# A change to a kernel

A Trainium2 kernel in raw Bass. Each change is traced through the code before it is run; then its result is given, and at the end why.

## The inputs

From the reference program:

~~~python
kernel_name = 'mk_cond_resid_d4_seqx_r4_e9d981'
~~~

The reference program's inputs, by name, type and shape:

~~~text
x: float32 [8, 256, 512]
cond_2048: float32 [8, 512]
L0_cond_b: float32 [512]
L1_cond_coupling: float32 [512, 512]
L1_cond_bias: float32 [512]
L2_cond_Wq: float32 [16, 256, 16]
L2_cond_Wk: float32 [16, 256, 16]
L2_cond_Wv: float32 [16, 256, 16]
L2_cond_Wo: float32 [256, 256]
L3_cond_W_emb: float32 [512, 1024]
L3_cond_b_emb: float32 [1024]
L3_cond_g_norm: float32 [512]
L3_cond_W_qkv: float32 [512, 1536]
L3_cond_g_q: float32 [32]
L3_cond_g_k: float32 [32]
L3_cond_W_out: float32 [512, 512]
~~~

## The kernel

This version passes the check below. Parts that the changes do not touch are left out, as marked.

~~~python
from contextlib import ExitStack
import concourse.bass as bass
from concourse import mybir
F32 = mybir.dt.float32
F16 = mybir.dt.float16
I32 = mybir.dt.int32
ALU = mybir.AluOpType
ACT = mybir.ActivationFunctionType
AX = mybir.AxisListType
RMAX = bass.bass_isa.ReduceOp.max
P = 128
DT = 0.01
H = DT / 2
EPSILON, ALPHA, BETA, CLAMP = 0.08, 0.7, 0.8, 20.0
SHIFT = ALPHA / BETA
RMS_EPS = 1e-6
BIG = 3.0e38
class Signal:
    def __init__(self, sem, per, base=0):
        self.sem, self.per, self.base, self.n = sem, per, base, 0
    def by(self, ins):
        self.n += 1
        ins.then_inc(self.sem, 1)
        return self.n
    def wait(self, eng, turn, n):
        eng.wait_ge(self.sem, turn * self.per + (self.base + n))
def build(nc, x, cond, L0_b, coupling, L1_bias, Wq, Wk, Wv, Wo, W_emb, b_emb, g_norm, W_qkv, g_q, g_k,
          W_out, out):
    B, T, D = x.shape
    TAPS = cond.shape[0]
    C = D // P
    TC = T // P
    CB = C * B
    HEADS, DK = Wq.shape[0], Wq.shape[2]
    DH = g_q.shape[0]
    NH = D // DH
    HPC = P // DH
# ... lines 38 to 40 left out
    with ExitStack() as ctx:
        def sb(name, shape, dt=F32):
            return ctx.enter_context(nc.sbuf_tensor(name, shape, dt))
        def sem(name):
            return ctx.enter_context(nc.semaphore(name))
# ... lines 46 to 48 left out
        c_hi = sb("c_hi", [P, C, D], F16)
        c_lo = sb("c_lo", [P, C, D], F16)
# ... lines 51 to 68 left out
        ebits = sb("ebits", [P, 2], I32)
        pow2 = sb("pow2", [P, 2])
        cs = sb("consts", [P, 10])
        bounds = sb("bounds", [P, 4])
        gains = sb("gains", [P, HPC + 1])
        of_head = sb("of_head", [P, HPC])
        Z = [sb(f"stage{k}_qp", [P, 2 * CB]) for k in range(4)]
        tanh_hl = sb("tanh_hl", [P, C, 2 * B], F16)
        tanh_f = sb("tanh_f", [P, CB])
        qsq = sb("qsq", [P, CB])
        yv = sb("q_minus_beta_p", [P, CB])
        wv_ = sb("linear_part", [P, CB])
        cub = sb("cubic_part", [P, CB])
        q_hd = sb("q_plus_drive", [P, CB])
        q_hd2 = sb("half_q_plus_drive", [P, CB])
        acc_hd = sb("acc_q_drive", [P, CB])
        acc = sb("acc_qp", [P, 2 * CB])
        acc_d = sb("acc_plus_drive", [P, CB])
        beta_p = sb("minus_beta_p", [P, CB])
        q3 = sb("q3_sum", [P, CB])
        qv = sb("q_unclipped", [P, CB])
        p3 = sb("p3_sum", [P, CB])
        q4h = sb("stage3_half_q", [P, CB])
        prod = sb("prod", [P, TAPS * CB])
        half = sb("half_sum", [P, 4 * CB])
# ... lines 94 to 139 left out
        rden3 = sb("rden3", [P, TC, NH])
        xl = [e2[:, j] for j in range(4)]
        bank = [ctx.enter_context(nc.psum_tensor(f"bank{i}", [P, 512], F32)) for i in range(5)]
        psC = ctx.enter_context(nc.psum_tensor("psC", [P, 4, 256], F32))
        bank += [psC[:, 0:2, :].rearrange("p a b -> p (a b)"), psC[:, 2:4, :].rearrange("p a b -> p (a b)")]
        bank.append(ctx.enter_context(nc.psum_tensor("bank7", [P, 512], F32)))
        psS = psC[:, 0:3, 0:CB]
        s_ld = sem("weights_loaded")
        s_lc = sem("coupling_loaded")
        s_lr = sem("rows_loaded")
# ... lines 150 to 160 left out
        s_const = sem("consts_ready")
        s_chi = sem("c_hi_ready")
        s_emb = sem("emb_products")
        s_prm = sem("params_ready")
# ... lines 165 to 168 left out
        s_xe = [sem(f"x_evacuated{j}") for j in range(2)]
        s_pad = sem("pad_cleared")
        s_drv = sem("drive_ready")
        s_q = [sem(f"stage{k}_q_ready") for k in range(4)]
        s_hi = [sem(f"stage{k}_tanh_hi") for k in range(4)]
        s_tf = [sem(f"stage{k}_tanh_f") for k in range(4)]
        s_sq = [sem(f"stage{k}_q_squared") for k in range(4)]
        s_lo = [sem(f"stage{k}_tanh_lo") for k in range(4)]
        s_mm = [sem(f"stage{k}_coupling") for k in range(4)]
        s_pv = sem("p_bounded_above")
        s_qv = sem("q_bounded_above")
        s_clip = sem("q_clipped")
        s_p0 = sem("stage0_p")
        s_p = [None] + [sem(f"stage{k}_p") for k in range(1, 4)]
        s_y = [sem(f"stage{k}_y") for k in range(4)]
        s_acc = sem("stage2_acc")
        s_accd = sem("acc_for_stage3")
        s_hd = [sem("stage0_q_plus_drive"), None, None, sem("stage3_acc_plus_drive")]
        s_w = [sem(f"stage{k}_linear") for k in range(4)]
        s_b = [sem(f"stage{k}_addend") for k in range(4)]
        s_tr = sem("trace_done")
        s_vm = sem("v_bound_parts_ready")
        s_vs = sem("v_scale_ready")
        s_vma = sem("v_bound_parts_all")
        block = ctx.enter_context(nc.Block())
        def r8(a):
            return a.rearrange("p (c b) -> p c b", b=B)
        def signal(name, per):
            return Signal(sem(name), per, 1)
        def tail_signals():
            return dict(
# ... lines 200 to 218 left out
        S = tail_signals()
        MAX_ROW, KEY_SCORES, WEIGHTED, HEAD_TURNED, L2_OUT = 0, (2, 4), 6, 8, 10
        @block.sync
        def _(sp):
            for signal_ in (s_xt, *s_xe, *(one_.sem for one_ in S.values())):
                sp.sem_inc(signal_, 1)
            sp.dma_start(coup, coupling.rearrange("(c p) m -> p c m", p=P)).then_inc(s_lc, 16)
            one = lambda a: a.rearrange("(o d) -> o d", o=1)
            sp.dma_start(rows[0:B, :], cond).then_inc(s_lr, 16)
# ... lines 228 to 230 left out
            for r, v in ((13, g_q), (14, g_k)):
                sp.dma_start(rows[r:r + 1, :].rearrange("o (h d) -> o h d", d=DH),
                             one(v).unsqueeze(1).to_broadcast([1, NH, DH])).then_inc(s_lr, 16)
            with sp.Fori(0, B // 2) as i:
                for j in range(4):
# ... lines 236 to 246 left out
            def masks(f):
                S["st"].wait(sp, f, 0)
                row = cond[bass.ds(f, 1), :]
                sp.dma_start(hmask[:], row.to_broadcast([DK, D])).then_inc(S["hm"].sem, 16)
                sp.dma_start(k2t[32:33, :], row).then_inc(S["hm"].sem, 16)
            def store(b):
                for tc in range(TC):
                    S["res"].wait(sp, b, tc + 1)
                    sp.dma_start(out[bass.ds(b, 1), tc * P:(tc + 1) * P, :].rearrange("o t d -> (o t) d"),
                                 res[:, tc]).then_inc(S["stored"].sem, 16)
# ... lines 257 to 309 left out
            def batch_params(f):
                S["xnt"].wait(pool, f, 0)
                S["h2"].wait(pool, f, 0)
                S["par"].by(g.tensor_copy(par[:], params[:, bass.ds(f, 1), :].rearrange("p o c -> p (o c)")))
            def x3_rms(f):
                S["ms"].wait(pool, f, 1)
                S["r3"].by(g.tensor_tensor(r3[:], ms3[:], halves[:, 0:TC], ALU.pow))
            def back(b):
                S["x3"].wait(pool, b, 2)
                S["rs"].wait(pool, b, 0)
                S["keep"].by(g.tensor_tensor(x3k, x3, ones[:].unsqueeze(2).to_broadcast([P, TC, D]), ALU.mult))
                for i in range(4):
                    S["hm3"].wait(pool, b, i + 1)
                    S["hr"].by(g.tensor_tensor(hr[:, i], hms[:, i], halves[:], ALU.pow))
# ... lines 324 to 331 left out
        def _(act):
            a = nc.scalar
            with act.Fori(0, B // 2) as i:
                for j in (1, 3):
# ... lines 336 to 339 left out
                    a.copy(dst[:, bass.ds(bb, 1)].rearrange("p o c t -> p (o c) t"),
                           bank[j][:].rearrange("p (c t) -> p c t", c=C)).then_inc(s_xe[1], 1)
            a.preload_act_table(ACT.Tanh)
            act.wait_ge(s_const, 1)
            scale = []
            for j in range(3):
                reg = act.alloc_register(f"tanh_scale{j}")
                act.reg_load(reg, cs[0:1, j:j + 1].bitcast(I32))
                scale.append(reg)
            with act.Fori(0, T) as t:
                step = act.snap(t + 1)
                for k in range(4):
                    src, s = ((q3[:], scale[2]), (Z[1][:, 0:CB], scale[0]), (Z[2][:, 0:CB], scale[0]),
                              (q4h[:], scale[1]))[k]
                    act.wait_ge(s_q[k], step)
                    a.activation(tanh_hl[:, :, 0:B], r8(src), ACT.Tanh, scale=s).then_inc(s_hi[k], 1)
                    a.activation(tanh_f[:], src, ACT.Tanh, scale=s).then_inc(s_tf[k], 1)
                    if k == 0:
                        act.wait_ge(s_clip, step)
                        a.activation(qsq[:], Z[0][:, 0:CB], ACT.Square, scale=scale[0]).then_inc(s_sq[0], 1)
                        a.activation(trace[:, bass.ds(t * CB, CB)], Z[0][:, 0:CB], ACT.Copy)
                    else:
                        a.activation(qsq[:], src, ACT.Square, scale=s).then_inc(s_sq[k], 1)
            act.wait_ge(s_clip, T + 1)
            a.activation(trace[:, T * CB:(T + 1) * CB], Z[0][:, 0:CB], ACT.Copy).then_inc(s_tr, 1)
            a.preload_act_table(ACT.Exp)
            act.wait_ge(s_vs, 1)
            def x2_first(f):
                S["xtr"].wait(act, f, 1)
                S["x3"].wait(act, f, 0)
                S["x2"].by(a.copy(x2[:, 0], bank[6][:]))
            def queries_values(f):
                S["proj"].wait(act, f, 1)
                S["st"].wait(act, f, 0)
                S["qkv2"].by(a.activation(q2t[0:DK, :], bank[6][0:DK, :], ACT.Copy, scale=SCALE2))
                S["proj"].wait(act, f, 2)
                S["pv"].wait(act, f, 0)
                S["qkv2"].by(a.copy(v2[:, :, 0:DK], bank[7][:, 0:C * DK].rearrange("p (c k) -> p c k", c=C)))
            def max_row(f):
                S["mt"].wait(act, f, 1)
                S["mrow"].by(a.copy(q2t[64:65, :], bank[6][0:1, :]))
            def key_exps(f, n):
                for kc in (2 * n, 2 * n + 1):
                    S["st"].wait(act, f, kc + 1)
                    S["e2"].by(a.activation(e2[:, kc], bank[6 + kc % 2][:], ACT.Exp))
            def head_turned(f):
                S["h2t"].wait(act, f, 1)
                S["h2e"].by(a.copy(head2t[:], bank[7][0:DK, :]))
            def x3_squares(f):
                S["xnp"].wait(act, f, 0)
                for tc in range(TC):
                    S["x3"].wait(act, f, tc + 1)
                    S["ss"].by(a.activation(x3n[:, tc], x3[:, tc], ACT.Square, accum_out=ss3[:, tc:tc + 1]))
            def normed_turned(f, b):
                S["par"].wait(act, f, 1)
                if b is not None:
                    S["qkv"].wait(act, b, 6)
                for dc in range(C):
                    if dc % 2 == 0:
                        S["xnp"].wait(act, f, dc // 2 + 1)
                    S["xnt"].by(a.activation(xnt[:, dc], bank[6 + dc // 2][:, (dc % 2) * T:(dc % 2 + 1) * T],
                                             ACT.Identity, bias=par[:, 8 + dc:9 + dc], scale=par[:, 4 + dc:5 + dc]))
            def back(b, f):
                def squares(i):
                    S["qkv"].wait(act, b, i // 2 * 3 + i % 2 + 1)
                    if i >= 2:
                        S["hs"].wait(act, b, i - 1)
                    S["sqr"].by(a.activation(sqs[i % 2][:], bank[i // 2 * 3 + i % 2][:], ACT.Square))
                def values(tc):
                    S["qkv"].wait(act, b, tc * 3 + 3)
                    S["pv3"].wait(act, b, 0)
                    S["v3"].by(a.activation(v3h[:, tc], bank[tc * 3 + 2][:], ACT.Copy, scale=vscale[:, 0:1]))
# ... lines 412 to 428 left out
                def exps(h):
                    S["m3"].wait(act, b, h + 1)
                    if h >= 2:
                        S["et"].wait(act, b, h - 1)
                    for tc in range(TC):
                        e = a.activation(e3[h % 2][:, tc], bank[h % 2][:, tc * T:(tc + 1) * T], ACT.Exp,
                                         bias=negmax3[:, h % 2, tc:tc + 1],
                                         accum_out=den3[:, tc, h:h + 1])
                    S["e3"].by(e)
# ... lines 438 to 473 left out
        def _(pe):
# ... lines 475 to 496 left out
            for n in range(2 * C):
                for c in range(C):
                    ins = mm(bank[4][:, 64 + n * B:64 + (n + 1) * B], wemb[:, c, n * P:(n + 1) * P], cols[:, c, 0:B],
                             start=(c == 0), stop=(c == C - 1))
            ins.then_inc(s_emb, 1)
            pe.wait_ge(s_fold, 1)
            for c in range(2):
                ins = mm(bank[7][0:DK, 0:T], fold[:], wo2[:, c], start=(c == 0), stop=(c == 1))
            ins.then_inc(s_wos, 1)
            pe.wait_ge(s_chi, 2)
            with pe.Fori(0, T) as t:
                step = pe.snap(t + 1)
                for k in range(4):
                    pe.wait_ge(s_hi[k], step)
                    for kc in range(C):
                        for m in range(C):
                            mm(psC[:, 0, m * B:(m + 1) * B], c_lo[:, kc, m * P:(m + 1) * P], tanh_hl[:, kc, 0:B],
                               start=(kc == 0 and m == 0), stop=False, skip_group_check=True)
                    pe.wait_ge(s_lo[k], step)
                    for m in range(C):
                        for kc in range(C):
                            ins = mm(psC[:, 0:2, m * B:(m + 1) * B], c_hi[:, kc, m * P:(m + 1) * P],
                                     tanh_hl[:, kc, :].rearrange("p (s b) -> p s b", s=2),
                                     start=False, stop=(kc == C - 1 and m == C - 1), skip_group_check=True)
                    ins.then_inc(s_mm[k], 1)
            pe.wait_ge(s_q[0], T + 1)
            def x2_turns(f):
                S["xnt"].wait(pe, f, 0)
                S["x2t"].wait(pe, f, 5)
                for tc in range(TC):
                    for c in range(C):
                        ins = tr(bank[6 + tc][:, c * P:(c + 1) * P], x2t[:, c, tc * P:(tc + 1) * P], ident[:])
                    S["xtr"].by(ins)
            def projections(f):
                S["x2"].wait(pe, f, 2)
                for tc in range(TC):
                    ins = mm(bank[6][:], wqk2[:, tc], x2[:, tc], start=(tc == 0), stop=(tc == TC - 1))
                S["proj"].by(ins)
                for c in range(C):
                    for tc in range(TC):
                        ins = mm(bank[7][:, c * DK:(c + 1) * DK], x2[:, tc, c * P:(c + 1) * P], wv2[:, tc],
                                 start=(tc == 0), stop=(tc == TC - 1))
                S["proj"].by(ins)
            def query_scores(f, n):
                if n == 0:
                    S["qkv2"].wait(pe, f, 2)
                    S["kk"].wait(pe, f, 1)
                    S["hm_done"].wait(pe, f, 2)
                for qc in (2 * n, 2 * n + 1):
                    if qc >= 2:
                        S["mx"].wait(pe, f, qc - 1)
                    S["sc"].by(mm(bank[6 + qc % 2][:], q2t[0:64, qc * P:(qc + 1) * P], k2t[0:64, :], start=True,
                                  stop=True))
            def max_row(f):
                S["mx"].wait(pe, f, 4)
                for qc in range(C):
                    ins = tr(bank[6][0:1, qc * P:(qc + 1) * P], negmax2[:, qc:qc + 1], ident[:])
                S["mt"].by(ins)
            def key_scores(f, n):
                if n == 0:
                    S["mrow"].wait(pe, f, 1)
                for kc in (2 * n, 2 * n + 1):
                    if kc >= 2:
                        S["e2"].wait(pe, f, kc - 1)
                    S["st"].by(mm(bank[6 + kc % 2][:], k2t[0:65, kc * P:(kc + 1) * P], q2t[0:65, :], start=True,
                                  stop=True))
            def weighted_values(f):
                S["e2"].wait(pe, f, 4)
                for qc in range(C):
                    for kc in range(C):
                        ins = mm(bank[6][:, qc * 17:(qc + 1) * 17], e2[:, kc, qc * P:(qc + 1) * P], v2[:, kc],
                                 start=(kc == 0), stop=(kc == C - 1))
                S["pv"].by(ins)
            def head_turned(f):
                S["h2"].wait(pe, f, 3)
                for qc in range(C):
                    ins = tr(bank[7][0:DK, qc * P:(qc + 1) * P], head2[:, qc], ident[:])
                S["h2t"].by(ins)
            def l2_out(f):
                S["h2e"].wait(pe, f, 1)
                for tc in range(TC):
                    S["o2"].by(mm(bank[6 + tc][:], wo_sum[:, tc * P:(tc + 1) * P], head2t[:], start=True, stop=True))
            def normed_turns(f):
                for dc in range(C):
                    for tc in range(TC):
                        S["x3n"].wait(pe, f, tc + 1)
                        ins = tr(bank[6 + dc // 2][:, (dc % 2) * T + tc * P:(dc % 2) * T + (tc + 1) * P],
                                 x3n[:, tc, dc * P:(dc + 1) * P], ident[:])
                    if dc % 2:
                        S["xnp"].by(ins)
            def back(b, f):
                def qkv(m):
                    tc, j = m // 3, m % 3
                    for dc in range(C):
                        ins = mm(bank[m][:], xnt[:, dc, tc * P:(tc + 1) * P], wqkv[:, dc, j * D:(j + 1) * D],
                                 start=(dc == 0), stop=(dc == C - 1))
                    S["qkv"].by(ins)
                def qk_turns(i):
                    S["qkn"].wait(pe, b, i + 1)
                    if i == 2:
                        S["v3l"].wait(pe, b, 1)
                    for c in range(C):
                        ins = tr(bank[i // 2 * 3 + i % 2][:, c * P:(c + 1) * P], qkn[i % 2][:, c * P:(c + 1) * P],
                                 ident[:])
                    S["qkp"].by(ins)
# ... lines 602 to 624 left out
                def scores(h):
                    c = h // HPC
                    if h >= 2:
                        S["e3"].wait(pe, b, h - 1)
                    for tc in range(TC):
                        ins = mm(bank[h % 2][:, tc * T:(tc + 1) * T], qth[h % HPC][:, c, tc * P:(tc + 1) * P],
                                 kt[:, c, :], start=True, stop=True)
                    S["s3"].by(ins)
                def turn(h):
                    S["e3"].wait(pe, b, h + 1)
                    if h >= 2:
                        S["etl"].wait(pe, b, h - 1)
                        S["eth"].wait(pe, b, h - 1)
                    for kc in range(TC):
                        for tc in range(TC):
                            ins = tr(bank[2 + h % 2][:, kc * T + tc * P:kc * T + (tc + 1) * P],
                                     e3[h % 2][:, tc, kc * P:(kc + 1) * P], ident[:])
                    S["et"].by(ins)
                def pv(h):
                    S["etl"].wait(pe, b, h + 1)
                    for tc in range(TC):
                        for n, (kc, e, vv) in enumerate((kc, e, vv) for e, vv in
                                                        ((e3t_lo, v3h), (e3t_hi, v3l), (e3t_hi, v3h))
                                                        for kc in range(TC)):
                            ins = mm(bank[4 + tc][:, h * DH:(h + 1) * DH], e[h % 2][:, kc, tc * P:(tc + 1) * P],
                                     vv[:, kc, h * DH:(h + 1) * DH], start=(n == 0), stop=(n == 3 * TC - 1))
                    S["pv3"].by(ins)
# ... lines 652 to 703 left out
        def _(dve):
            v = nc.vector
            STT = v.scalar_tensor_tensor
            chain = [0]
            def link(ins):
                chain[0] += 1
                ins.then_inc(s_vec0, 1)
                dve.wait_ge(s_vec0, chain[0])
            dve.wait_ge(s_lc, 16)
            v.tensor_reduce(cmax[:, 0:1], coup.rearrange("p c m -> p (c m)"), AX.X, ALU.max,
                            apply_absolute_value=True).then_inc(s_cm, 1)
            dve.wait_ge(s_colp, 1)
            v.tensor_copy(cols[:].rearrange("p c r -> p (c r)"), bank[4][:, 0:64]).then_inc(s_cols, 1)
# ... lines 717 to 723 left out
            for n, (src, f) in enumerate(((two_e, 2.0 ** -14), (two_e, 2.0 ** -13), (two_e, 2.0 ** -14 / 3),
# ... lines 725 to 727 left out
                                          (two_e, 2.0 ** -14 / H))):
                v.tensor_scalar(cs[:, n:n + 1], src, f, None, ALU.mult)
            link(v.tensor_scalar(pow2[:, 1:2], two_me, 2.0 ** 14, None, ALU.mult))
            v.tensor_copy(taps[:].rearrange("p k (c b) -> p k c b", b=B),
                          cols[:, :, 0:TAPS].rearrange("p c k -> p k c").unsqueeze(3).to_broadcast([P, TAPS, C, B]))
            link(v.tensor_scalar(neg_bias[:], cols[:, :, 9], -1.0, SHIFT, ALU.mult, ALU.add))
            link(v.tensor_tensor(cmaxb[:], cols[:, :, 8], neg_bias[:], ALU.subtract))
            v.tensor_copy(r8(conv_bias[:]), cmaxb[:].unsqueeze(2).to_broadcast([P, C, B]))
            v.tensor_copy(h_sigma[:], cs[:, 3:4].to_broadcast([P, CB])).then_inc(s_par, 1)
            v.memset(bounds[:, 0:1], BIG)
            v.memset(bounds[:, 1:2], -BIG)
            v.memset(bounds[:, 2:3], BIG)
            link(v.memset(bounds[:, 3:4], -BIG))
            link(v.tensor_scalar(r8(Z[0][:, 0:CB]), cols[:, :, 0:B], pow2[:, 1:2], None, ALU.mult))
            v.tensor_scalar(q3[:], Z[0][:, 0:CB], 3.0, None, ALU.mult)
            link(v.tensor_scalar(p3[:], Z[0][:, 0:CB], cs[:, 8:9], None, ALU.add))
            link(v.tensor_scalar(p3[:], p3[:], 3.0, None, ALU.mult))
            link(v.tensor_reduce(of_head[:], ident[:].rearrange("p (r j) -> p r j", j=DH), AX.X, ALU.add))
            link(v.tensor_scalar(gains[:, HPC:HPC + 1], cols[:, 0, 14:15], SCALE3, None, ALU.mult))
            link(v.tensor_scalar(gains[:, 0:HPC], of_head[:], cols[:, 0, 13:14], None, ALU.mult))
            v.tensor_reduce(fold[:], ident[:].rearrange("p (a j) -> p j a", j=DK), AX.X, ALU.add).then_inc(s_fold, 1)
            with dve.Fori(0, B // 2) as i:
                for j in (0, 2):
# ... lines 751 to 756 left out
            for mc in range(C):
# ... lines 758 to 760 left out
                ins = v.tensor_tensor(c_lo[:, mc], coup_t[:, mc], c_hi[:, mc], ALU.subtract)
            ins.then_inc(s_chi, 1)
            dve.wait_ge(s_emb, 1)
            emb = bank[4][:, 64:64 + 2 * CB].rearrange("p (n b) -> p n b", b=B)
# ... lines 765 to 768 left out
            link(v.tensor_tensor(pr[:, 4:8], emb[:, 0:4], bc(11), ALU.add))
            link(v.tensor_scalar(pr[:, 4:8], pr[:, 4:8], 1.0, None, ALU.add))
            v.tensor_tensor(pr[:, 4:8], pr[:, 4:8], bc(10), ALU.mult).then_inc(s_prm, 1)
            dve.wait_ge(s_prm, 1)
            dve.wait_ge(s_ld, 16 * 7)
            v.tensor_reduce(vmax[:, 0:1], params[:, :, 4:12], AX.XY, ALU.max,
                            apply_absolute_value=True)
            link(v.tensor_reduce(wvmax[:], wqkv[:, :, 2 * D:3 * D], AX.X, ALU.max, apply_absolute_value=True))
            v.tensor_reduce(vmax[:, 1:2], wvmax[:], AX.X, ALU.max).then_inc(s_vm, 1)
            dve.wait_ge(s_wos, 1)
            link(v.tensor_copy(wo_sum[:], bank[7][0:DK, 0:T]))
            v.tensor_scalar(q3[:], Z[0][:, 0:CB], 3.0, None, ALU.mult).then_inc(s_chi, 1)
            v.tensor_scalar(cs[:, 9:10], two_e, 2.0 ** -14 / H, None, ALU.mult).then_inc(s_const, 1)
            dve.wait_ge(s_chi, 2)
            dve.wait_ge(s_const, 1)
            v.tensor_copy(yv[:], q3[:]).then_inc(s_q[0], 1)
            def reduced(k, step):
                dve.wait_ge(s_b[k], step)
                dve.wait_ge(s_mm[k], step)
                v.tensor_reduce((Z[1][:, 0:CB], Z[2][:, 0:CB], q4h[:], q3[:])[k], psS.rearrange("p s c -> p c s"),
                                AX.X, ALU.add).then_inc(s_q[(k + 1) % 4], 1)
            def clip_q(step):
                v.tensor_scalar(p3[:], p3[:], 1.0 / 3.0, bounds[:, 2:3], ALU.mult, ALU.min).then_inc(s_pv, 1)
                dve.wait_ge(s_q[0], step)
                v.tensor_scalar(qv[:], q3[:], 1.0 / 3.0, bounds[:, 0:1], ALU.mult, ALU.min).then_inc(s_qv, 1)
                dve.wait_ge(s_qv, step)
                v.tensor_scalar(Z[0][:, 0:CB], qv[:], bounds[:, 1:2], None, ALU.max).then_inc(s_clip, 1)
            def addend(k, step, dr):
                q, p = Z[k][:, 0:CB], Z[k][:, CB:2 * CB]
                if k in (1, 2):
                    dve.wait_ge(s_q[k], step)
                    STT(yv[:], p, -BETA, q, ALU.mult, ALU.add).then_inc(s_y[k], 1)
                    if k == 1:
                        v.tensor_tensor(acc[:], Z[1][:], Z[0][:], ALU.subtract)
                    else:
                        STT(acc[:], Z[2][:], 2.0, acc[:], ALU.mult, ALU.add).then_inc(s_acc, 1)
                if k == 3:
                    dve.wait_ge(s_q[3], step)
                    dve.wait_ge(s_accd, step)
                    STT(acc_hd[:], q4h[:], 2.0, acc_d[:], ALU.mult, ALU.add).then_inc(s_hd[3], 1)
                    STT(yv[:], q4h[:], 2.0, beta_p[:], ALU.mult, ALU.add).then_inc(s_y[3], 1)
                dve.wait_ge(s_tf[k], step)
                v.tensor_tensor(tanh_hl[:, :, B:2 * B], r8(tanh_f[:]), tanh_hl[:, :, 0:B],
                                ALU.subtract).then_inc(s_lo[k], 1)
                if k == 0:
                    dve.wait_ge(s_pv, step)
                    v.tensor_scalar(Z[0][:, CB:2 * CB], p3[:], bounds[:, 3:4], None, ALU.max).then_inc(s_p0, 1)
                    dve.wait_ge(s_clip, step)
                    dve.wait_ge(s_drv, step)
                    v.tensor_tensor(q_hd[:], dr, q, ALU.add).then_inc(s_hd[0], 1)
                    dve.wait_ge(s_p0, step)
                    STT(yv[:], p, -BETA, q, ALU.mult, ALU.add).then_inc(s_y[0], 1)
                dve.wait_ge(s_sq[k], step)
                STT(cub[:], qsq[:], 3.0, q if k < 3 else q4h[:], ALU.subtract, ALU.mult)
                if k == 0:
                    dve.wait_ge(s_hd[0], step)
                if k == 3:
                    dve.wait_ge(s_hd[3], step)
                STT(wv_[:], p, -H, (q_hd, q_hd, q_hd2, acc_hd)[k][:], ALU.mult, ALU.add).then_inc(s_w[k], 1)
                dve.wait_ge(s_y[k], step)
                if k < 3:
                    STT(Z[k + 1][:, CB:2 * CB], yv[:], (1, 1, 2)[k] * H * EPSILON, Z[0][:, CB:2 * CB],
                        ALU.mult, ALU.add).then_inc(s_p[k + 1], 1)
                else:
                    STT(p3[:], yv[:], H * EPSILON, acc[:, CB:2 * CB], ALU.mult, ALU.add)
                dve.wait_ge(s_w[k], step)
                STT(psC[:, 2, 0:CB], cub[:], -(1, 1, 1, 2)[k] * H / 3, wv_[:], ALU.mult,
                    ALU.add).then_inc(s_b[k], 1)
                if k == 0:
                    STT(q_hd2[:], q, 0.5, dr, ALU.mult, ALU.add)
                if k == 1:
                    v.tensor_copy(bounds[:], cs[:, 4:8])
                if k == 2:
                    dve.wait_ge(s_p[3], step)
                    v.tensor_scalar(beta_p[:], Z[3][:, CB:2 * CB], -BETA, None, ALU.mult)
                    dve.wait_ge(s_acc, step)
                    v.tensor_tensor(acc_d[:], dr, acc[:, 0:CB], ALU.add)
                    v.tensor_tensor(acc[:, CB:2 * CB], Z[3][:, CB:2 * CB], acc[:, CB:2 * CB],
                                    ALU.add).then_inc(s_accd, 1)
            def stages(step, dr):
                clip_q(step)
                for k in range(3):
                    addend(k, step, dr)
                    reduced(k, step)
                addend(3, step, dr)
            stages(1, drive[:, 0])
            with dve.Fori(0, T - 1) as t:
                step = dve.snap(t + 1)
                after = dve.snap(t + 2)
                reduced(3, step)
                stages(after, drive[:, bass.ds(t + 1, 1), :].rearrange("p o c -> p (o c)"))
            reduced(3, T)
            clip_q(T + 1)
            dve.wait_ge(s_vma, 2)
            link(v.tensor_scalar(vscale[:, 1:2], vmax[:, 2:3], (D ** 0.5 + 1) * 1.01 * D, vmax[:, 3:4], ALU.mult,
                                 ALU.mult))
            link(v.tensor_scalar(vscale[:, 1:2], vscale[:, 1:2], 2.0 ** -100, 2.0 ** 100, ALU.max, ALU.min))
            link(v.tensor_scalar(vbits[:, 0:1], vscale[:, 1:2].bitcast(I32), 0x7F800000, None, ALU.bitwise_and))
            link(v.tensor_scalar(vbits[:, 1:2], vbits[:, 0:1], -1.0, float(254 << 23), ALU.mult, ALU.add))
            v.tensor_scalar(vscale[:, 0:1], vbits[:, 1:2].bitcast(F32), 2.0 ** 14, None,
                            ALU.mult).then_inc(s_vs, 1)
# ... lines 870 to 885 left out
            def x2_second(f):
                S["xtr"].wait(dve, f, 2)
                S["x2"].by(v.tensor_copy(x2[:, 1], bank[7][:]))
            def keys(f):
                S["proj"].wait(dve, f, 1)
                S["qkv2"].wait(dve, f, 1)
                S["hm"].wait(dve, f, 32)
                S["kk"].by(v.tensor_tensor(k2t[0:DK, :], bank[6][32:32 + DK, :], hmask[:], ALU.mult))
            def query_maxima(f, n):
                for qc in (2 * n, 2 * n + 1):
                    S["sc"].wait(dve, f, qc + 1)
                    S["mx"].by(v.tensor_reduce(negmax2[:, qc:qc + 1], bank[6 + qc % 2][:], AX.X, ALU.max, negate=True))
            def head(f):
                S["pv"].wait(dve, f, 1)
                O = bank[6][:, 0:C * 17].rearrange("p (c k) -> p c k", k=17)
                S["h2"].by(v.reciprocal(rden2[:], O[:, :, DK]))
                S["par"].wait(dve, f, 1)
                S["h2"].wait(dve, f, 1)
                S["h2"].by(v.tensor_tensor(rmask2[:], rden2[:], par[:, 0:C], ALU.mult))
                S["h2"].wait(dve, f, 2)
                S["h2"].by(v.tensor_tensor(head2[:], O[:, :, 0:DK], rmask2[:].unsqueeze(2).to_broadcast([P, C, DK]),
                                           ALU.mult))
            def x3_sum(f):
                S["keep"].wait(dve, f, 0)
                for tc in range(TC):
                    S["o2"].wait(dve, f, tc + 1)
                    S["x3"].by(v.tensor_tensor(x3[:, tc], bank[6 + tc][:], x2[:, tc], ALU.add))
            def x3_mean(f):
                S["ss"].wait(dve, f, 2)
                S["ms"].by(v.tensor_scalar(ms3[:], ss3[:], 1.0 / D, RMS_EPS, ALU.mult, ALU.add))
            def x3_normed(f):
                S["r3"].wait(dve, f, 1)
                S["xnp"].wait(dve, f, 0)
                for tc in range(TC):
                    S["x3n"].by(v.tensor_scalar(x3n[:, tc], x3[:, tc], r3[:, tc:tc + 1], None, ALU.mult))
            def back(b, f):
                def head_queries(tc):
                    S["qkt"].wait(dve, b, 3 * tc + 2)
                    for r in (2, 3):
                        S["qkt2"].by(v.tensor_scalar(qth[r][:, :, tc * P:(tc + 1) * P],
                                                     bank[tc * 3][:].rearrange("p (c t) -> p c t", c=C),
                                                     gains[:, r:r + 1], None, ALU.mult))
                def normed(i):
                    S["sqr"].wait(dve, b, i + 1)
                    S["hs"].by(v.tensor_reduce(hss[:, i], sqs[i % 2][:].rearrange("p (h d) -> p h d", d=DH), AX.X, ALU.add))
                    S["hs"].wait(dve, b, i + 1)
                    S["hm3"].by(v.tensor_scalar(hms[:, i], hss[:, i], 1.0 / DH, RMS_EPS, ALU.mult, ALU.add))
                    S["hr"].wait(dve, b, i + 1)
                    if i >= 2:
                        S["qkp"].wait(dve, b, i - 1)
                    S["qkn"].by(v.tensor_tensor(qkn[i % 2][:].rearrange("p (h d) -> p h d", d=DH),
                                                bank[i // 2 * 3 + i % 2][:].rearrange("p (h d) -> p h d", d=DH),
                                                hr[:, i].unsqueeze(2).to_broadcast([P, NH, DH]), ALU.mult))
                def values_low(tc):
                    S["v3"].wait(dve, b, tc + 1)
                    S["v3l"].by(STT(v3l[:, tc], bank[tc * 3 + 2][:], vscale[:, 0:1], v3h[:, tc], ALU.mult,
                                    ALU.subtract))
# ... lines 943 to 959 left out
                def maxima(h):
                    S["s3"].wait(dve, b, h + 1)
                    S["m3"].by(v.tensor_reduce(negmax3[:, h % 2], bank[h % 2][:].rearrange("p (q k) -> p q k", k=T),
                                               AX.X, ALU.max, negate=True))
# ... lines 964 to 1015 left out
_INS = ["x", "cond_2048", "L0_cond_b", "L1_cond_coupling", "L1_cond_bias", "L2_cond_Wq", "L2_cond_Wk", "L2_cond_Wv",
        "L2_cond_Wo", "L3_cond_W_emb", "L3_cond_b_emb", "L3_cond_g_norm", "L3_cond_W_qkv", "L3_cond_g_q",
        "L3_cond_g_k", "L3_cond_W_out"]
def kernel(**inputs):
# ... lines 1020 to 1025 left out
    for name in _INS:
        a = np.ascontiguousarray(inputs[name])
        arrays[f"in_{name}"] = a
        args.append(nc.dram_tensor(f"in_{name}", a.shape, mybir.dt.from_np(a.dtype), kind="ExternalInput").ap())
    args.append(nc.dram_tensor("out", inputs["x"].shape, mybir.dt.float32, kind="ExternalOutput").ap())
# ... lines 1031 to 1034 left out
~~~

## The check

Each version is built for the chip and then run in the instruction-level simulator with its race detector on. The run must end, and the outputs must be finite and agree with the reference within bounds. A version can fail by a data race, a semaphore race, a deadlock, NaN or inf, wrong values, a read of memory that it has not written, or a refusal by the build. The simulator fills memory that was never written with NaN and refuses most reads of bytes that still belong to an earlier tile. The race detector takes semaphore waits and drains, with what follows from them, as order. Queue order serves between TensorE's matmuls and transposes, except in the row-tile case below; on another engine it does not order a compute instruction's write after an earlier compute instruction's read, whatever the distance. It also counts as data races, when nothing orders them, two engines on one PSUM bank and 32-partition quadrant, reads included; two matmuls from different row tiles of one tiling mode into one bank and quadrant; and two Pool instructions in which different Q7 cores both read or both write the same 16 partitions, the cores being counted from each operand's start partition. A wait on an engine's compute instruction covers its earlier compute instructions. Most reads of SBUF or PSUM bytes last written under another tensor's name are refused, padding included.

## Change 1, to the kernel above

~~~diff
--- before.py
+++ after.py
@@ -69,7 +69,8 @@
         ebits = sb("ebits", [P, 2], I32)
         pow2 = sb("pow2", [P, 2])
         cs = sb("consts", [P, 10])
-        bounds = sb("bounds", [P, 4])
+        upper = sb("upper_qp", [P, 2 * CB])
+        lower = sb("lower_qp", [P, 2 * CB])
         gains = sb("gains", [P, HPC + 1])
         of_head = sb("of_head", [P, HPC])
         Z = [sb(f"stage{k}_qp", [P, 2 * CB]) for k in range(4)]
@@ -81,13 +82,12 @@
         cub = sb("cubic_part", [P, CB])
         q_hd = sb("q_plus_drive", [P, CB])
         q_hd2 = sb("half_q_plus_drive", [P, CB])
-        acc_hd = sb("acc_q_drive", [P, CB])
+        acc_hd = sb("sum_but_slope_3", [P, CB])
         acc = sb("acc_qp", [P, 2 * CB])
         acc_d = sb("acc_plus_drive", [P, CB])
-        beta_p = sb("minus_beta_p", [P, CB])
-        q3 = sb("q3_sum", [P, CB])
-        qv = sb("q_unclipped", [P, CB])
-        p3 = sb("p3_sum", [P, CB])
+        sum3 = sb("qp_times_3", [P, 2 * CB])
+        q3, p3 = sum3[:, 0:CB], sum3[:, CB:2 * CB]
+        unclipped = sb("unclipped_qp", [P, 2 * CB])
         q4h = sb("stage3_half_q", [P, CB])
         prod = sb("prod", [P, TAPS * CB])
         half = sb("half_sum", [P, 4 * CB])
@@ -140,10 +140,12 @@
         rden3 = sb("rden3", [P, TC, NH])
         xl = [e2[:, j] for j in range(4)]
         bank = [ctx.enter_context(nc.psum_tensor(f"bank{i}", [P, 512], F32)) for i in range(5)]
-        psC = ctx.enter_context(nc.psum_tensor("psC", [P, 4, 256], F32))
-        bank += [psC[:, 0:2, :].rearrange("p a b -> p (a b)"), psC[:, 2:4, :].rearrange("p a b -> p (a b)")]
-        bank.append(ctx.enter_context(nc.psum_tensor("bank7", [P, 512], F32)))
-        psS = psC[:, 0:3, 0:CB]
+        psC = ctx.enter_context(nc.psum_tensor("psC", [P, 6, 256], F32))
+        bank += [psC[:, 2 * i:2 * i + 2, :].rearrange("p a b -> p (a b)") for i in range(3)]
+        HALF = CB // 2
+        CH = C // 2
+        ps_half = [psC[:, 0:3, 0:HALF], psC[:, 3:6, 0:HALF]]
+        ps_prod = [psC[:, 0:2, 0:HALF], psC[:, 4:6, 0:HALF]]
         s_ld = sem("weights_loaded")
         s_lc = sem("coupling_loaded")
         s_lr = sem("rows_loaded")
@@ -169,21 +171,18 @@
         s_xe = [sem(f"x_evacuated{j}") for j in range(2)]
         s_pad = sem("pad_cleared")
         s_drv = sem("drive_ready")
-        s_q = [sem(f"stage{k}_q_ready") for k in range(4)]
-        s_hi = [sem(f"stage{k}_tanh_hi") for k in range(4)]
-        s_tf = [sem(f"stage{k}_tanh_f") for k in range(4)]
+        s_q, s_hi, s_tf, s_lo, s_mm = ([[sem(f"stage{k}_{name}_half{x}") for x in range(2)] for k in range(4)]
+                                       for name in ("q", "tanh_hi", "tanh_f", "tanh_lo", "coupling"))
         s_sq = [sem(f"stage{k}_q_squared") for k in range(4)]
-        s_lo = [sem(f"stage{k}_tanh_lo") for k in range(4)]
-        s_mm = [sem(f"stage{k}_coupling") for k in range(4)]
-        s_pv = sem("p_bounded_above")
-        s_qv = sem("q_bounded_above")
-        s_clip = sem("q_clipped")
-        s_p0 = sem("stage0_p")
+        s_up = sem("qp_bounded_above")
+        s_clip = sem("qp_clipped")
         s_p = [None] + [sem(f"stage{k}_p") for k in range(1, 4)]
-        s_y = [sem(f"stage{k}_y") for k in range(4)]
-        s_acc = sem("stage2_acc")
-        s_accd = sem("acc_for_stage3")
-        s_hd = [sem("stage0_q_plus_drive"), None, None, sem("stage3_acc_plus_drive")]
+        s_y = [sem(f"stage{k}_y") for k in range(3)]
+        s_acc = [None, sem("stage1_acc"), sem("stage2_acc")]
+        s_accd = sem("acc_plus_drive")
+        s_accp = sem("acc_p_ready")
+        s_hd = [sem("stage0_q_plus_drive"), None, None, sem("stage3_acc_plus_slope")]
+        s_hd2 = sem("half_q_plus_drive")
         s_w = [sem(f"stage{k}_linear") for k in range(4)]
         s_b = [sem(f"stage{k}_addend") for k in range(4)]
         s_tr = sem("trace_done")
@@ -349,11 +348,14 @@
             with act.Fori(0, T) as t:
                 step = act.snap(t + 1)
                 for k in range(4):
-                    src, s = ((q3[:], scale[2]), (Z[1][:, 0:CB], scale[0]), (Z[2][:, 0:CB], scale[0]),
+                    src, s = ((q3, scale[2]), (Z[1][:, 0:CB], scale[0]), (Z[2][:, 0:CB], scale[0]),
                               (q4h[:], scale[1]))[k]
-                    act.wait_ge(s_q[k], step)
-                    a.activation(tanh_hl[:, :, 0:B], r8(src), ACT.Tanh, scale=s).then_inc(s_hi[k], 1)
-                    a.activation(tanh_f[:], src, ACT.Tanh, scale=s).then_inc(s_tf[k], 1)
+                    for x in range(2):
+                        act.wait_ge(s_q[k][x], step)
+                        a.activation(tanh_hl[:, CH * x:CH * (x + 1), 0:B], r8(src)[:, CH * x:CH * (x + 1)], ACT.Tanh,
+                                     scale=s).then_inc(s_hi[k][x], 1)
+                        a.activation(tanh_f[:, HALF * x:HALF * (x + 1)], src[:, HALF * x:HALF * (x + 1)], ACT.Tanh,
+                                     scale=s).then_inc(s_tf[k][x], 1)
                     if k == 0:
                         act.wait_ge(s_clip, step)
                         a.activation(qsq[:], Z[0][:, 0:CB], ACT.Square, scale=scale[0]).then_inc(s_sq[0], 1)
@@ -507,19 +509,34 @@
             with pe.Fori(0, T) as t:
                 step = pe.snap(t + 1)
                 for k in range(4):
-                    pe.wait_ge(s_hi[k], step)
-                    for kc in range(C):
-                        for m in range(C):
-                            mm(psC[:, 0, m * B:(m + 1) * B], c_lo[:, kc, m * P:(m + 1) * P], tanh_hl[:, kc, 0:B],
-                               start=(kc == 0 and m == 0), stop=False, skip_group_check=True)
-                    pe.wait_ge(s_lo[k], step)
-                    for m in range(C):
-                        for kc in range(C):
-                            ins = mm(psC[:, 0:2, m * B:(m + 1) * B], c_hi[:, kc, m * P:(m + 1) * P],
-                                     tanh_hl[:, kc, :].rearrange("p (s b) -> p s b", s=2),
-                                     start=False, stop=(kc == C - 1 and m == C - 1), skip_group_check=True)
-                    ins.then_inc(s_mm[k], 1)
-            pe.wait_ge(s_q[0], T + 1)
+                    def lows(x, y):
+                        for kc in range(CH * x, CH * (x + 1)):
+                            for m in range(CH):
+                                mm(ps_prod[y][:, y, m * B:(m + 1) * B],
+                                   c_lo[:, kc, (CH * y + m) * P:(CH * y + m + 1) * P], tanh_hl[:, kc, 0:B],
+                                   start=(kc == 0 and m == 0), stop=False, skip_group_check=True)
+                    def highs(x, y):
+                        for m in range(CH):
+                            for kc in range(CH * x, CH * (x + 1)):
+                                both = tanh_hl[:, kc, :].rearrange("p (s b) -> p s b", s=2)
+                                ins = mm(ps_prod[y][:, :, m * B:(m + 1) * B],
+                                         c_hi[:, kc, (CH * y + m) * P:(CH * y + m + 1) * P], both,
+                                         start=False, stop=(kc == C - 1 and m == CH - 1), skip_group_check=True)
+                        return ins
+                    pe.wait_ge(s_hi[k][0], step)
+                    lows(0, 0)
+                    pe.wait_ge(s_q[k][1], step)
+                    lows(0, 1)
+                    pe.wait_ge(s_hi[k][1], step)
+                    lows(1, 0)
+                    pe.wait_ge(s_lo[k][0], step)
+                    highs(0, 0)
+                    highs(0, 1)
+                    pe.wait_ge(s_lo[k][1], step)
+                    highs(1, 0).then_inc(s_mm[k][0], 1)
+                    lows(1, 1)
+                    highs(1, 1).then_inc(s_mm[k][1], 1)
+            pe.wait_ge(s_q[0][1], T + 1)
             def x2_turns(f):
                 S["xnt"].wait(pe, f, 0)
                 S["x2t"].wait(pe, f, 5)
@@ -734,14 +751,12 @@
             link(v.tensor_tensor(cmaxb[:], cols[:, :, 8], neg_bias[:], ALU.subtract))
             v.tensor_copy(r8(conv_bias[:]), cmaxb[:].unsqueeze(2).to_broadcast([P, C, B]))
             v.tensor_copy(h_sigma[:], cs[:, 3:4].to_broadcast([P, CB])).then_inc(s_par, 1)
-            v.memset(bounds[:, 0:1], BIG)
-            v.memset(bounds[:, 1:2], -BIG)
-            v.memset(bounds[:, 2:3], BIG)
-            link(v.memset(bounds[:, 3:4], -BIG))
+            v.memset(upper[:], BIG)
+            v.memset(lower[:], -BIG)
             link(v.tensor_scalar(r8(Z[0][:, 0:CB]), cols[:, :, 0:B], pow2[:, 1:2], None, ALU.mult))
-            v.tensor_scalar(q3[:], Z[0][:, 0:CB], 3.0, None, ALU.mult)
-            link(v.tensor_scalar(p3[:], Z[0][:, 0:CB], cs[:, 8:9], None, ALU.add))
-            link(v.tensor_scalar(p3[:], p3[:], 3.0, None, ALU.mult))
+            v.tensor_scalar(q3, Z[0][:, 0:CB], 3.0, None, ALU.mult)
+            link(v.tensor_scalar(p3, Z[0][:, 0:CB], cs[:, 8:9], None, ALU.add))
+            link(v.tensor_scalar(p3, p3, 3.0, None, ALU.mult))
             link(v.tensor_reduce(of_head[:], ident[:].rearrange("p (r j) -> p r j", j=DH), AX.X, ALU.add))
             link(v.tensor_scalar(gains[:, HPC:HPC + 1], cols[:, 0, 14:15], SCALE3, None, ALU.mult))
             link(v.tensor_scalar(gains[:, 0:HPC], of_head[:], cols[:, 0, 13:14], None, ALU.mult))
@@ -777,88 +792,104 @@
             v.tensor_reduce(vmax[:, 1:2], wvmax[:], AX.X, ALU.max).then_inc(s_vm, 1)
             dve.wait_ge(s_wos, 1)
             link(v.tensor_copy(wo_sum[:], bank[7][0:DK, 0:T]))
-            v.tensor_scalar(q3[:], Z[0][:, 0:CB], 3.0, None, ALU.mult).then_inc(s_chi, 1)
+            v.tensor_scalar(q3, Z[0][:, 0:CB], 3.0, None, ALU.mult).then_inc(s_chi, 1)
             v.tensor_scalar(cs[:, 9:10], two_e, 2.0 ** -14 / H, None, ALU.mult).then_inc(s_const, 1)
             dve.wait_ge(s_chi, 2)
             dve.wait_ge(s_const, 1)
-            v.tensor_copy(yv[:], q3[:]).then_inc(s_q[0], 1)
-            def reduced(k, step):
-                dve.wait_ge(s_b[k], step)
-                dve.wait_ge(s_mm[k], step)
-                v.tensor_reduce((Z[1][:, 0:CB], Z[2][:, 0:CB], q4h[:], q3[:])[k], psS.rearrange("p s c -> p c s"),
-                                AX.X, ALU.add).then_inc(s_q[(k + 1) % 4], 1)
-            def clip_q(step):
-                v.tensor_scalar(p3[:], p3[:], 1.0 / 3.0, bounds[:, 2:3], ALU.mult, ALU.min).then_inc(s_pv, 1)
-                dve.wait_ge(s_q[0], step)
-                v.tensor_scalar(qv[:], q3[:], 1.0 / 3.0, bounds[:, 0:1], ALU.mult, ALU.min).then_inc(s_qv, 1)
-                dve.wait_ge(s_qv, step)
-                v.tensor_scalar(Z[0][:, 0:CB], qv[:], bounds[:, 1:2], None, ALU.max).then_inc(s_clip, 1)
+            for x in range(2):
+                v.tensor_copy(yv[:, x:x + 1], q3[:, x:x + 1]).then_inc(s_q[0][x], 1)
+            def reduced(k, x, step):
+                if x == 0:
+                    dve.wait_ge(s_b[k], step)
+                dve.wait_ge(s_mm[k][x], step)
+                v.tensor_reduce((Z[1], Z[2], q4h, sum3)[k][:, HALF * x:HALF * (x + 1)],
+                                ps_half[x].rearrange("p s c -> p c s"), AX.X,
+                                ALU.add).then_inc(s_q[(k + 1) % 4][x], 1)
+            def clip_above(step):
+                dve.wait_ge(s_q[0][0], step)
+                dve.wait_ge(s_q[0][1], step)
+                STT(unclipped[:], sum3[:], 1.0 / 3.0, upper[:], ALU.mult, ALU.min).then_inc(s_up, 1)
+            def clip_below(step):
+                dve.wait_ge(s_up, step)
+                v.tensor_tensor(Z[0][:], unclipped[:], lower[:], ALU.max).then_inc(s_clip, 1)
+            def low_part(k, x, step):
+                dve.wait_ge(s_tf[k][x], step)
+                c = slice(CH * x, CH * (x + 1))
+                v.tensor_tensor(tanh_hl[:, c, B:2 * B], r8(tanh_f[:])[:, c], tanh_hl[:, c, 0:B],
+                                ALU.subtract).then_inc(s_lo[k][x], 1)
             def addend(k, step, dr):
                 q, p = Z[k][:, 0:CB], Z[k][:, CB:2 * CB]
-                if k in (1, 2):
-                    dve.wait_ge(s_q[k], step)
-                    STT(yv[:], p, -BETA, q, ALU.mult, ALU.add).then_inc(s_y[k], 1)
-                    if k == 1:
-                        v.tensor_tensor(acc[:], Z[1][:], Z[0][:], ALU.subtract)
-                    else:
-                        STT(acc[:], Z[2][:], 2.0, acc[:], ALU.mult, ALU.add).then_inc(s_acc, 1)
-                if k == 3:
-                    dve.wait_ge(s_q[3], step)
-                    dve.wait_ge(s_accd, step)
-                    STT(acc_hd[:], q4h[:], 2.0, acc_d[:], ALU.mult, ALU.add).then_inc(s_hd[3], 1)
-                    STT(yv[:], q4h[:], 2.0, beta_p[:], ALU.mult, ALU.add).then_inc(s_y[3], 1)
-                dve.wait_ge(s_tf[k], step)
-                v.tensor_tensor(tanh_hl[:, :, B:2 * B], r8(tanh_f[:]), tanh_hl[:, :, 0:B],
-                                ALU.subtract).then_inc(s_lo[k], 1)
                 if k == 0:
-                    dve.wait_ge(s_pv, step)
-                    v.tensor_scalar(Z[0][:, CB:2 * CB], p3[:], bounds[:, 3:4], None, ALU.max).then_inc(s_p0, 1)
+                    clip_above(step)
+                    low_part(0, 0, step)
+                    clip_below(step)
+                    low_part(0, 1, step)
                     dve.wait_ge(s_clip, step)
                     dve.wait_ge(s_drv, step)
                     v.tensor_tensor(q_hd[:], dr, q, ALU.add).then_inc(s_hd[0], 1)
-                    dve.wait_ge(s_p0, step)
                     STT(yv[:], p, -BETA, q, ALU.mult, ALU.add).then_inc(s_y[0], 1)
+                if k in (1, 2):
+                    dve.wait_ge(s_q[k][0], step)
+                    dve.wait_ge(s_q[k][1], step)
+                    STT(yv[:], p, -BETA, q, ALU.mult, ALU.add).then_inc(s_y[k], 1)
+                    low_part(k, 0, step)
+                    if k == 1:
+                        v.tensor_tensor(acc[:], Z[1][:], Z[0][:], ALU.subtract).then_inc(s_acc[1], 1)
+                    else:
+                        dve.wait_ge(s_acc[1], step)
+                        STT(acc[:], Z[2][:], 2.0, acc[:], ALU.mult, ALU.add).then_inc(s_acc[2], 1)
+                    low_part(k, 1, step)
+                if k == 3:
+                    dve.wait_ge(s_q[3][0], step)
+                    dve.wait_ge(s_q[3][1], step)
+                    dve.wait_ge(s_accd, step)
+                    STT(acc_hd[:], q4h[:], 2.0, acc_d[:], ALU.mult, ALU.add).then_inc(s_hd[3], 1)
+                    low_part(3, 0, step)
+                    STT(acc[:, CB:2 * CB], p, 1.0 - H * EPSILON * BETA, acc[:, CB:2 * CB], ALU.mult,
+                        ALU.add).then_inc(s_accp, 1)
+                    low_part(3, 1, step)
                 dve.wait_ge(s_sq[k], step)
                 STT(cub[:], qsq[:], 3.0, q if k < 3 else q4h[:], ALU.subtract, ALU.mult)
-                if k == 0:
-                    dve.wait_ge(s_hd[0], step)
-                if k == 3:
-                    dve.wait_ge(s_hd[3], step)
+                if k in (0, 3):
+                    dve.wait_ge(s_hd[k], step)
+                if k == 2:
+                    dve.wait_ge(s_hd2, step)
                 STT(wv_[:], p, -H, (q_hd, q_hd, q_hd2, acc_hd)[k][:], ALU.mult, ALU.add).then_inc(s_w[k], 1)
-                dve.wait_ge(s_y[k], step)
                 if k < 3:
+                    dve.wait_ge(s_y[k], step)
                     STT(Z[k + 1][:, CB:2 * CB], yv[:], (1, 1, 2)[k] * H * EPSILON, Z[0][:, CB:2 * CB],
                         ALU.mult, ALU.add).then_inc(s_p[k + 1], 1)
                 else:
-                    STT(p3[:], yv[:], H * EPSILON, acc[:, CB:2 * CB], ALU.mult, ALU.add)
+                    dve.wait_ge(s_accp, step)
+                    STT(p3, q4h[:], 2 * H * EPSILON, acc[:, CB:2 * CB], ALU.mult, ALU.add)
                 dve.wait_ge(s_w[k], step)
-                STT(psC[:, 2, 0:CB], cub[:], -(1, 1, 1, 2)[k] * H / 3, wv_[:], ALU.mult,
-                    ALU.add).then_inc(s_b[k], 1)
-                if k == 0:
-                    STT(q_hd2[:], q, 0.5, dr, ALU.mult, ALU.add)
-                if k == 1:
-                    v.tensor_copy(bounds[:], cs[:, 4:8])
-                if k == 2:
-                    dve.wait_ge(s_p[3], step)
-                    v.tensor_scalar(beta_p[:], Z[3][:, CB:2 * CB], -BETA, None, ALU.mult)
-                    dve.wait_ge(s_acc, step)
-                    v.tensor_tensor(acc_d[:], dr, acc[:, 0:CB], ALU.add)
-                    v.tensor_tensor(acc[:, CB:2 * CB], Z[3][:, CB:2 * CB], acc[:, CB:2 * CB],
-                                    ALU.add).then_inc(s_accd, 1)
+                STT(psC[:, 2:4, 0:HALF], cub[:].rearrange("p (x c) -> p x c", x=2), -(1, 1, 1, 2)[k] * H / 3,
+                    wv_[:].rearrange("p (x c) -> p x c", x=2), ALU.mult, ALU.add).then_inc(s_b[k], 1)
             def stages(step, dr):
-                clip_q(step)
                 for k in range(3):
                     addend(k, step, dr)
-                    reduced(k, step)
+                    reduced(k, 0, step)
+                    if k == 0:
+                        STT(q_hd2[:], Z[0][:, 0:CB], 0.5, dr, ALU.mult, ALU.add).then_inc(s_hd2, 1)
+                    if k == 2:
+                        dve.wait_ge(s_acc[2], step)
+                        v.tensor_tensor(acc_d[:], dr, acc[:, 0:CB], ALU.add).then_inc(s_accd, 1)
+                    reduced(k, 1, step)
                 addend(3, step, dr)
             stages(1, drive[:, 0])
+            for t_, (q_bound, p_bound) in ((upper, (cs[:, 4:5], cs[:, 6:7])), (lower, (cs[:, 5:6], cs[:, 7:8]))):
+                link(v.tensor_copy(t_[:, 0:CB], q_bound.to_broadcast([P, CB])))
+                link(v.tensor_copy(t_[:, CB:2 * CB], p_bound.to_broadcast([P, CB])))
             with dve.Fori(0, T - 1) as t:
                 step = dve.snap(t + 1)
                 after = dve.snap(t + 2)
-                reduced(3, step)
+                reduced(3, 0, step)
+                reduced(3, 1, step)
                 stages(after, drive[:, bass.ds(t + 1, 1), :].rearrange("p o c -> p (o c)"))
-            reduced(3, T)
-            clip_q(T + 1)
+            reduced(3, 0, T)
+            reduced(3, 1, T)
+            clip_above(T + 1)
+            clip_below(T + 1)
             dve.wait_ge(s_vma, 2)
             link(v.tensor_scalar(vscale[:, 1:2], vmax[:, 2:3], (D ** 0.5 + 1) * 1.01 * D, vmax[:, 3:4], ALU.mult,
                                  ALU.mult))
~~~

### Trace

1. Hunks in order.
- H1: `bounds` replaced by `upper`, `lower` [P, 2CB].
- H2: `beta_p`, `qv` removed; `q3`, `p3` become views of `sum3`; new `unclipped`; `acc_hd` renamed.
- H3: `psC` becomes [P, 6, 256]; bank[5..7] are its row pairs; new `HALF`, `CH`, `ps_half`, `ps_prod`.
- H4: s_q, s_hi, s_tf, s_lo, s_mm split per half; new s_up, s_acc[1..2], s_accp, s_hd2; s_pv, s_qv, s_p0, s_y[3] removed.
- H5: ScalarE tanh per half.
- H6: PE matmuls split into `lows`/`highs` by input half x and output half y.
- H7: memsets of `upper`, `lower`.
- H8: DVE `reduced` per half, `clip_above`, `clip_below`, `low_part`, `addend` reordered, bounds copied after the first step.

2. Shapes. From `pr[:, 4:8]` and `bank[4][:, 0:64]`: C = 4, CH = 2. `cols[:, :, 8]` follows the B rows of cond, and TAPS = cond.shape[0] = B, so B = 8 fits, CB = 32, HALF = 16. A psC row is 1 KiB: rows 0,1 are bank 5, rows 2,3 bank 6, rows 4,5 bank 7; 5 + 3 = 8 banks as before. Half 0: products in rows 0,1 (bank 5), addend in row 2 (bank 6). Half 1: addend in row 3 (bank 6), products in rows 4,5 (bank 7). Semaphores grow by about 20 against the 256 on the core, of which some are reserved; the total cannot be formed, as tail_signals is partly left out.

3. Accumulation. The Trainium skill, "PSUM — Partial Sum Buffer", states that `first_mm` clears the written bits of the whole bank and later matmuls overwrite where the bit is clear. Bank 5: `lows(0, 0)` has start at kc=0, m=0, writes row 0; row 1 is first overwritten by `highs(0, 0)`. Bank 7: `lows(0, 1)` writes `ps_prod[1][:, 1]` = row 5 with start at kc=0, m=0. `highs(0, 1)` writes hi·hi to row 4 (overwrite, bit clear) and hi·lo to row 5 (adds). `lows(1, 1)` has kc=2,3, no start, adds to row 5. The reduce sums three rows, so the placement is immaterial. All 4 kc are covered for each y. Sums are complete.

4. PE write against DVE read, bank 5. `lows(0, 0)` of stage k follows s_hi[k][0], which follows `act.wait_ge(s_q[k][0], step)`, incremented by the reduce that read bank 5. Ordered. Bank 7: `pe.wait_ge(s_q[k][1], step)` precedes `lows(0, 1)`. At step 1, k=0, s_q[0][1] comes from the copy after `link(v.tensor_copy(wo_sum[:], bank[7]...))`, so the earlier bank 7 read is covered. Counts: s_q[0][x] is 1 after the copies, T+1 after `reduced(3, x, T)`, matching `pe.wait_ge(s_q[0][1], T + 1)`. Bank 6 is DVE only in the loop: the addend write follows waits on s_q[k][0..1] in `addend` or `clip_above`; reads follow `dve.wait_ge(s_b[k], step)`.

5. tanh buffers. ScalarE writes `tanh_hl` half 0 at stage k+1 after s_q[k+1][0], which follows s_mm[k][0], set by `highs(1, 0)`. PE reads of kc 0,1 (`lows(0,*)`, `highs(0,*)`) all come earlier and are covered; the later `lows(1, 1)`, `highs(1, 1)` read kc 2,3 only. Half 1 waits via s_mm[k][1]. `low_part` writes follow s_tf, which covers the s_hi activation and so the same chain. `lows(1, 0)` reads only columns 0:B of half 1 while `low_part(k, 1)` writes B:2B: disjoint.

6. Removed waits on DVE. The old code never waited on s_p[1], s_p[2] directly; `dve.wait_ge(s_b[k], step)` covers them, as s_b's instruction follows the p write. The removed `dve.wait_ge(s_p[3], step)` is covered likewise by `reduced(2, 0)`. `p3` is written before s_b[3]'s instruction, awaited in `reduced(3, 0)`, then read by `clip_above`. Covered.

7. `acc[:, CB:2*CB]` at k=3: written at k=2 (s_acc[2], awaited before `acc_d`). `acc_d` reads 0:CB only. `p3` waits s_accp. Next step k=1 overwrites `acc`: earlier reads (`acc_d`, `p3`) are covered by s_b[3]. `q_hd2` write: the prior read by `wv_` at k=2 of the previous step is covered by s_w[2]; read after s_hd2. `acc_d` write against the previous `acc_hd` read: covered by s_hd[3]. `acc_hd` write against `wv_` read: s_w[3].

8. `yv`. At k=1 the write follows the k=0 read (s_p[1] instruction), covered by s_b[0]. Step 1: copies into `yv[:, 0:2]` carry s_q[0][x], awaited in `clip_above` before `yv` is written.

9. Z[0] write by `clip_below`. DVE readers of the previous step (`q_hd`, `yv`, `cub`, `wv_`, `q_hd2`, `acc`, Z[k+1] p at k≤2) are covered by s_b[3]. ScalarE readers: Square and trace Copy at k=0; DVE waits s_tf[1][0] later, which covers them. First step: Z[0] read by the q3 scalar carrying s_chi, awaited. After the loop, `clip_below(T + 1)` waits s_up ≥ T+1: T+1 increments exist. `unclipped` rewrite follows s_clip of the step before.

10. `sum3` q part. `reduced(3, x)` writes after s_b[3]; ScalarE tanh of q3 is covered by s_tf[0]; `clip_above` read by s_up. `p3` write at k=3 follows the s_up wait of the same step. Z[1], Z[2], `q4h` writes: ScalarE Square covered by s_sq of the step before. `reduced(3, ·)` leaves `q4h` alone.

11. `qsq`. ScalarE rewrites it at stage k+1 after s_q[k+1][1], from a DVE instruction after `cub`, and after the s_w wait that covers it. `cub` rewrite follows s_b; `cub` read follows s_w, whose instruction comes after `cub`. `tanh_f` half x rewrite follows s_q[k+1][x], after both `low_part` calls.

12. `upper`, `lower`. Memsets are covered by the next `link`. The copies after `stages(1, ...)` overwrite them: reads at step 1 covered by s_up and s_clip waits. Is the `link` count valid? These links stand in straight code between two `Fori` loops; `chain` counts on, and the loop body has no link. Columns: old bounds = cs[4:8] = (q upper, q lower, p upper, p lower); new upper = cs4, cs6, lower = cs5, cs7. Same map, effective from step 2 as before.

13. Arithmetic. Old p3 = Hε(2·q4h − β·p) + p + acc_p. New: (1 − Hεβ)·p + acc_p, then + 2Hε·q4h. Equal. `acc_d` reads `acc[:, 0:CB]` after s_acc[2], unchanged. Addend layout "p (x c)" sends columns 0:16 to row 2, 16:32 to row 3, matching output chunks CH·y + m.

14. Deadlock, stage 0, step 1. DVE: clip_above, waits s_tf[0][0] (ScalarE needs only s_q[0][0]), clip_below, s_tf[0][1]; ScalarE then waits s_clip, given. PE gets s_lo both; `reduced(0, 0)` waits s_mm[0][0], which needs s_lo[0][1], already issued. PE's s_q[k][1] wait is met here by the copy that carries s_q[0][1], and in later stages by the previous stage's last reduce. No cycle.

15. Tail. ScalarE and PE tail use of banks 6, 7 follows s_q[0][1] ≥ T+1, which covers both reduces. Legality: addend STT has SBUF inputs and an fp32 PSUM output; each reduce has one PSUM input spanning two banks, as a 3-row pattern of step 256 elements within the tensor row. Parts of back, kernel, tail_signals and x2_features are left out and not judged.

16. Forecast. No fault found. The riskiest new access is `lows(0, 1)` writing bank 7 against the previous `reduced(·, 1)` read, closed by `pe.wait_ge(s_q[k][1], step)`. A pass is expected; a race or semaphore shortage is the residual risk.

Verdict before the run: it passes the check (chance of passing: 80 in 100).

### Result

The version passed the check.

## Why change 1 passed

A near version failed with a data race:

~~~text
RaceCondition: Single-core race (core 0)
WRITE(q_minus_beta_p) without proper synchronization with prior op WRITE(q_minus_beta_p) which is DVE instruction #64, but this WRITE is only synchronized with DVE instructions through #63.
Prior Instruction I-2445 : DVE TensorCopy wait:S[consts_ready]>=1 out=[dt.float32@q_minus_beta_p_set:[[32, 128], [1, 1]]] in=[dt.float32@qp_times_3_set:[[64, 128], [1, 1]]]  update:S[stage0_q_half0]++1
Current Instruction I-2446 : DVE TensorCopy out=[dt.float32@q_minus_beta_p_set:[[32, 128], [1, 1]]] in=[dt.float32@qp_times_3_set:[[64, 128], [1, 1]]]  update:S[stage0_q_half1]++1
~~~

From that version to this one:

~~~diff
--- before.py
+++ after.py
@@ -798,5 +798,5 @@
             dve.wait_ge(s_const, 1)
             for x in range(2):
-                v.tensor_copy(yv[:, 0:1], q3[:, 0:1]).then_inc(s_q[0][x], 1)
+                v.tensor_copy(yv[:, x:x + 1], q3[:, x:x + 1]).then_inc(s_q[0][x], 1)
             def reduced(k, x, step):
                 if x == 0:
~~~

The narrowest place is the start-up loop that the change adds to prime the split semaphores: `v.tensor_copy(yv[:, x:x + 1], q3[:, x:x + 1]).then_inc(s_q[0][x], 1)`. The two copies stand next to each other on DVE with no wait between them. They hold only because the index `x:x + 1` sends them to columns 0 and 1 of `yv`.

The near version wrote `yv[:, 0:1]` both times. The message names that pair: I-2445 (update `stage0_q_half0`) and I-2446 (update `stage0_q_half1`), both writing `q_minus_beta_p`, the second synchronized only through DVE instruction #63 while the first is #64. The rule comes from the message: two DVE writes to the same bytes need a wait or an explicit drain between them, queue order does not serve. The original kernel had a single copy there, so no such pair existed. Both near-version copies carried the same value, so harm on a chip is unlikely (not run).

The next write of `yv` is ordered by the waits on `s_q[0][0]` and `s_q[0][1]` in `clip_above`. The other tight spot, `lows(0, 1)` into bank 7 against the earlier reduce, is closed by `pe.wait_ge(s_q[k][1], step)`. The pass is a simulator result only.

The trace in hindsight. Steps 4, 8 and 12 carried the forecast. Step 8 ordered the copies against the later `yv` write but never checked the two copies against each other, the near version's fault.

Step 11: "`tanh_f` half x rewrite follows s_q[k+1][x], after both `low_part` calls" is true: ScalarE waits on the DVE reduce that increments s_q[k+1][x], and a wait on an engine's compute instruction covers its earlier compute instructions, both `low_part` reads included.

Step 4: "Bank 6 is DVE only" holds within the time loop, the limit that the step itself states.

Step 2's B = 8 was inferred; the printed row step 32 for `q_minus_beta_p` confirms CB = 32. Its "about 20" new semaphores recount to 20 + 5 − 5 = 20, since the old single `s_acc` also goes. The pass settles the semaphore total and the two-bank reduce and the two-row addend patterns for the build.

To carry over. When one semaphore is split in two and a dummy instruction is duplicated to prime each half, check that the copies on the same engine write disjoint bytes or have a wait or an explicit drain between them.
